# A change to a kernel

A Trainium2 kernel in Tile. Each change is traced through the code before it is run; then its result is given, and at the end why.

## The reference

~~~python
import numpy as np
import jax
import jax.numpy as jnp
def _softmax(x, axis=-1):
    return jax.nn.softmax(x, axis=axis)
def _gelu(x):
    return jax.nn.gelu(x, approximate=True)
def _silu(x):
    return jax.nn.silu(x)
def _sigmoid(x):
    return jax.nn.sigmoid(x)
def _layernorm(x, axis=-1, eps=1e-5):
    m = jnp.mean(x, axis=axis, keepdims=True)
    v = jnp.var(x, axis=axis, keepdims=True)
    return (x - m) / jnp.sqrt(v + eps)
def _scatter_add(tgt, idx, src, axis=0):
    return tgt.at[idx].add(src)
def _segment_sum(src, seg, n):
    return jax.ops.segment_sum(src, seg, n)
kernel_name = 'mk_adj_seq_d1_adj_256_870abe'
def setup_inputs(seed: int = 0):
    np.random.seed(seed)
    _w = jnp.asarray
    def _rec_inputs():
        import jax
        import jax.numpy as jnp
        _gk = jax.random.key(seed)
        x = -9.806e-05 + 1 * jax.random.normal(jax.random.fold_in(_gk, 1), (16, 1024, 256), jnp.float32)
        _a = jax.random.bernoulli(jax.random.fold_in(_gk, 2), 0.00390625, (1024, 1024))
        _a = jnp.logical_or(_a, jnp.swapaxes(_a, -1, -2))
        _a = jnp.logical_or(_a, jnp.eye(1024, dtype=bool))
        _af = _a.astype(jnp.float32)
        _af = _af * jax.random.uniform(jax.random.fold_in(_gk, 3), (1024, 1024), jnp.float32, 0.05, 0.189921)
        adj = _af
        return x, adj
    x, adj = _rec_inputs()
    def _L0_gnn_setup():
        import jax, jax.numpy as jnp
        import numpy as np
        B, C, D = (16, 128, 256)
        key = jax.random.key(seed)
        ks = jax.random.split(key, 12)
        s = 0.05
        return {'h_t': jax.random.normal(ks[0], (B, C, D), jnp.float32), 'A_a': jax.random.normal(ks[1], (C, C), jnp.float32) * s, 'A_m': jax.random.normal(ks[2], (C, C), jnp.float32) * s, 'W1': jax.random.normal(ks[3], (2 * D, D), jnp.float32) * s, 'b1': jax.random.normal(ks[4], (D,), jnp.float32) * s, 'W2': jax.random.normal(ks[5], (D, 1), jnp.float32) * s, 'b2': jax.random.normal(ks[6], (1,), jnp.float32) * s, 'Wa': jax.random.normal(ks[7], (D, D), jnp.float32) * s, 'ba': jax.random.normal(ks[8], (D,), jnp.float32) * s, 'Wm': jax.random.normal(ks[9], (D, D), jnp.float32) * s, 'bm': jax.random.normal(ks[10], (D,), jnp.float32) * s, 'beta1': jnp.float32(1.0), 'beta2': jnp.float32(1.0), 'beta3': jnp.float32(1.0)}
    _L0_gnn_all = _L0_gnn_setup()
    _L0_gnn_in = {k: v for k, v in _L0_gnn_all.items() if k in ('W1', 'b1', 'W2', 'b2', 'Wa', 'ba', 'Wm', 'bm', 'beta1', 'beta2', 'beta3', )}
    del _L0_gnn_all
    return {
        "x": x,
        "adj": adj,
        "L0_gnn_W1": _L0_gnn_in["W1"],
        "L0_gnn_b1": _L0_gnn_in["b1"],
        "L0_gnn_W2": _L0_gnn_in["W2"],
        "L0_gnn_b2": _L0_gnn_in["b2"],
        "L0_gnn_Wa": _L0_gnn_in["Wa"],
        "L0_gnn_ba": _L0_gnn_in["ba"],
        "L0_gnn_Wm": _L0_gnn_in["Wm"],
        "L0_gnn_bm": _L0_gnn_in["bm"],
        "L0_gnn_beta1": _L0_gnn_in["beta1"],
        "L0_gnn_beta2": _L0_gnn_in["beta2"],
        "L0_gnn_beta3": _L0_gnn_in["beta3"],
    }
def reference(x, adj, L0_gnn_W1, L0_gnn_b1, L0_gnn_W2, L0_gnn_b2, L0_gnn_Wa, L0_gnn_ba, L0_gnn_Wm, L0_gnn_bm, L0_gnn_beta1, L0_gnn_beta2, L0_gnn_beta3):
    import jax
    import jax.numpy as jnp
    def _L0_gnn_ref(h_t, A_a, A_m, W1, b1, W2, b2, Wa, ba, Wm, bm, beta1, beta2, beta3):
        import jax, jax.numpy as jnp
        import numpy as np
        B, C, D = (16, 128, 256)
        d = h_t.shape[-1]
        pre_u = jnp.einsum('bud,dk->buk', h_t, W1[:d])
        pre_v = jnp.einsum('bvd,dk->bvk', h_t, W1[d:])
        hidden = jax.nn.relu(pre_u[:, :, None, :] + pre_v[:, None, :, :] + b1)
        S = jax.nn.sigmoid(jnp.einsum('buvk,ko->buvo', hidden, W2)[..., 0] + b2[0])
        a_t = jnp.einsum('buv,bud->bvd', S * A_a, h_t)
        m_t = jnp.einsum('uv,bud->bvd', A_m, h_t) * h_t
        z_t = beta1 * h_t + beta2 * (jnp.einsum('bvd,de->bve', a_t, Wa) + ba) + beta3 * (jnp.einsum('bvd,de->bve', m_t, Wm) + bm)
        return z_t
    x = _L0_gnn_ref(x, adj, adj, L0_gnn_W1, L0_gnn_b1, L0_gnn_W2, L0_gnn_b2, L0_gnn_Wa, L0_gnn_ba, L0_gnn_Wm, L0_gnn_bm, L0_gnn_beta1, L0_gnn_beta2, L0_gnn_beta3)
    return x
~~~

## The kernel

This version passes the check below. Parts that the changes do not touch are left out, as marked.

~~~python
from contextlib import ExitStack
import concourse.bass as bass
import concourse.tile as tile
from concourse import bass_isa, mybir
from concourse._compat import with_exitstack
FP = mybir.dt.float32
FR = mybir.dt.float32r
I32 = mybir.dt.int32
AF = mybir.ActivationFunctionType
ALU = mybir.AluOpType
AX = mybir.AxisListType
P = 128
@with_exitstack
def kernel_body(
    ctx: ExitStack,
    tc: tile.TileContext,
    x: bass.AP,
    xT: bass.AP,
    adj: bass.AP,
    adjT: bass.AP,
    W1: bass.AP,
    b1: bass.AP,
# ... lines 23 to 32 left out
):
    nc = tc.nc
    B, N, D = x.shape
    NT = N // P
    DC = D // P
    GB = 4
    NG = B // GB
    GD = GB * D
    W = 64
    NW = P // W
    TW = 5
    E = TW * P
    S = 24
    U = W // 2
    Q = 4
    V = W // Q
    QUARTERS = [[0], [0, 1], [1, 2], [2, 3], [3]]
    RC = 5 + S
    BIG = float(N * N)
    assert D == 256 and DC == 2 and NW == 2 and S % 8 == 0 and TW == Q + 1
    const = ctx.enter_context(tc.tile_pool(name="const", bufs=1))
    dram = ctx.enter_context(tc.tile_pool(name="dram", bufs=1, space=bass.MemoryType.DRAM))
    table = [dram.tile([N, 2 * GD], FP, name=f"table{g}") for g in range(NG)]
    adj_flat = adjT.rearrange("v (u one) -> (v u) one", one=1)
    x_rows = x.rearrange("b n d -> n b d")
    xT_rows = xT.rearrange("b (c p) n -> p (b c) n", p=P)
    def load_rows(src, n, name, engine=nc.scalar):
        t = const.tile([P, n], FP, name=name)
        engine.dma_start(t, bass.AP(tensor=src.tensor, offset=src.offset, ap=[[0, P], [1, n]]))
        return t
    def load_weights(src, name, engine=nc.scalar):
        t = const.tile([P, DC, D], FP, name=name)
        engine.dma_start(t, src.rearrange("(c p) k -> p c k", p=P))
        return t
# ... lines 67 to 70 left out
    b2_b = load_rows(b2, 1, "b2_b")
    def fixed(shape, name, dt=FP):
        return const.tile(shape, dt, name=name)
# ... lines 74 to 91 left out
    MID = TW // 2
# ... lines 93 to 117 left out
    ahead = sums[:, 0].rearrange("p w q v -> p (w q) v")
# ... lines 119 to 122 left out
    def of(q, n=1):
        return hv[:, :, q:q + n, :].to_broadcast([P, NW, n, V])
# ... lines 125 to 139 left out
    nc.vector.tensor_scalar(edge, inw, 0.0, None, ALU.is_equal)
    def spread(parts, v):
        nc.vector.tensor_copy(parts, v)
        nc.vector.tensor_tensor(parts[W:], v[W:], parts[W:].bitcast(FP), ALU.subtract)
        nc.vector.tensor_scalar(parts, parts.bitcast(FP), edge, None, ALU.mult)
    b1_p = fixed([P, D], "b1_p", FR)
    bias_p = fixed([P, D], "bias_p", FR)
    uidx = const.tile([P, NT * NW, TW], I32, name="uidx")
    vidx = const.tile([P, NT * NW, TW], I32, name="vidx")
    val = const.tile([P, NT * NW, TW], FP, name="val")
    onehot = const.tile([P, NT * NW, 2 * Q, V], mybir.dt.bfloat16, name="onehot")
    whose = const.tile([P, NT * NW, E], mybir.dt.uint8, name="whose")
    thr = const.tile([P, NT], FP, name="thr")
    rest = const.tile([P, NT], FP, name="rest")
    nc.gpsimd.memset(val, 0.0)
    turns = const.tile([P, NT + 1], I32, name="turns")
    main = ctx.enter_context(ExitStack())
    gat = main.enter_context(tc.tile_pool(name="gat", bufs=1))
    one = main.enter_context(tc.tile_pool(name="one", bufs=1))
    big = main.enter_context(tc.tile_pool(name="big", bufs=2))
    hts = main.enter_context(tc.tile_pool(name="hts", bufs=NT + 2))
    hta = main.enter_context(tc.tile_pool(name="hta", bufs=2))
    wk = main.enter_context(tc.tile_pool(name="wk", bufs=3))
    psc = main.enter_context(tc.tile_pool(name="psc", bufs=2, space=bass.MemoryType.PSUM))
    psa = main.enter_context(tc.tile_pool(name="psa", bufs=1, space=bass.MemoryType.PSUM))
    psm = main.enter_context(tc.tile_pool(name="psm", bufs=2, space=bass.MemoryType.PSUM))
    def small(name):
        return psm.tile([P, 512], FP, name="misc")
    def aside(vt):
        return psc.tile([P, GD], FP, name="pc") if vt < EARLY - 1 else small("pl")
    NF = 7
    EARLY = 4
    fetched = []
    for i in range(NF):
        fetched.append(gat.tile([P, 2 * GD], FP, name=f"fetched{i}"))
    def lists(vt):
        key = fetched[vt + 1][:, :N] if vt < EARLY else big.tile([P, N], FP, name="key", bufs=1)
        (nc.sync if 2 <= vt < EARLY else nc.gpsimd).dma_start(key, adjT[vt * P:(vt + 1) * P, :])
        yield "load"
        R = wk.tile([P, RC], FP, name="R", bufs=4)
        top = R[:, 5:5 + S]
        count = wk.tile([P, 1], FP, name="count", bufs=4)
        unread = one.tile([P, N], mybir.dt.uint8, name="unread")
        for c in range(0, N, N if vt < EARLY else N // 2):
            c = slice(c, c + (N if vt < EARLY else N // 2))
            nc.vector.scalar_tensor_tensor(key[:, c], key[:, c], 0.0, ukey[:, c], ALU.not_equal, ALU.mult)
            yield "op"
        yield "slot"
        nc.scalar.activation(unread, key, AF.Sign, accum_out=count)
        yield "cut"
        cand = wk.tile([P, N // P, 8], FP, name="cand", bufs=2)
        for c in range(N // P):
            nc.vector.max(cand[:, c, :], key[:, c * P:(c + 1) * P])
            if c < N // P - 1:
                yield "op"
        yield "cut"
        cut = wk.tile([P, 1], FP, name="cut", bufs=2)
        nc.vector.tensor_reduce(cut, cand[:, :, 7], AX.X, ALU.max)
        yield "op"
        keys = cand.rearrange("p c e -> p (c e)")
        nc.vector.scalar_tensor_tensor(keys, keys, cut, keys, ALU.is_ge, ALU.mult)
        yield "op"
        for s in range(0, S, 8):
            nc.vector.max(top[:, s:s + 8], keys)
            yield "op"
            if s + 8 < S:
                nc.vector.scalar_tensor_tensor(keys, keys, top[:, s + 7:s + 8], keys, ALU.is_lt, ALU.mult)
                yield "op"
        used = wk.tile([P, S], FP, name="used", bufs=4)
        nc.vector.tensor_scalar(used, top, 0.0, None, ALU.is_gt, ALU.add, accum_out=R[:, 0:1])
        yield "op"
        nc.vector.tensor_scalar(R[:, 2:3], row, float(N), float(vt * P * N), ALU.mult, ALU.add)
# ... lines 212 to 217 left out
        for i in range(4):
            nc.tensor.matmul(pw[:, i:i + 1], sums[:, i].rearrange("p w q v -> p (w q v)"), R[:, 0:1],
                             start=True, stop=True)
        yield "wait"
        first = R[:, 1:2]
        from_ = wk.tile([P, 1], FP, name="from", bufs=4)
        nc.vector.tensor_scalar(from_, pw[:, 1:2], base, low_, ALU.add, ALU.max)
        yield "op"
        nc.vector.scalar_tensor_tensor(first, from_, high_, pw[:, 0:1], ALU.min, ALU.add)
        yield "op"
        nc.vector.tensor_scalar(from_, pw[:, 2:3], second_, since, ALU.add, ALU.max)
        yield "op"
        nc.vector.tensor_tensor(from_, pw[:, 3:4], from_, ALU.max)
        yield "op"
        held = wk.tile([P, 1], FP, name="held", bufs=4)
        nc.vector.tensor_scalar(held, first, -1.0, until, ALU.mult, ALU.add)
        yield "op"
        nc.vector.tensor_scalar(held, held, 0.0, R[:, 0:1], ALU.max, ALU.min)
        yield "op"
        nc.vector.scalar_tensor_tensor(held, first, from_, held, ALU.is_ge, ALU.mult)
        yield "op"
        nc.vector.tensor_tensor(R[:, 0:1], held, first, ALU.add)
        yield "op"
        nc.vector.tensor_tensor(rest[:, vt:vt + 1], count, held, ALU.subtract)
        yield "cut"
        mark = big.tile([P, E], FP, name="made", bufs=1)
        nc.vector.tensor_scalar(mark, slot, R[:, 0:1], None, ALU.is_lt)
        yield "op"
        none = wk.tile([P, 1], FP, name="none", bufs=4)
        nc.vector.tensor_scalar(none, held, 0.0, float(N + 1), ALU.is_equal, ALU.mult)
        yield "op"
        nc.vector.tensor_scalar(held, held, -1.0, None, ALU.add)
        yield "op"
        nc.vector.scalar_tensor_tensor(mark, slot, first, mark, ALU.is_ge, ALU.mult)
        yield "op"
        last = wk.tile([P, 1], FP, name="last", bufs=4)
        nc.vector.scalar_tensor_tensor(used, nth, held, top, ALU.is_equal, ALU.mult, accum_out=last)
        yield "op"
        nc.vector.tensor_tensor(thr[:, vt:vt + 1], last, none, ALU.add)
        yield "op"
        RR = wk.tile([P, NW, RC], FP, name="RR", bufs=2)
        few = wk.tile([P, E], mybir.dt.uint8, name="few", bufs=2)
        yield "slot"
        nc.scalar.copy(few, mark)
        for w, mine in enumerate((soon, late)):
            nc.vector.tensor_scalar(RR[:, w, :], R, mine, None, ALU.mult)
        yield "step"
        for w in range(NW):
            for h in range(2):
                (nc.gpsimd if vt < EARLY else nc.scalar).dma_start(whose[h * W:(h + 1) * W, vt * NW + w, :], few[w * W:(w + 1) * W])
        pe = aside(vt)
        for j in range(TW):
            nc.tensor.matmul(pe[:, j * NW * RC:(j + 1) * NW * RC], mark[:, j * P:(j + 1) * P],
                             RR.rearrange("p w r -> p (w r)"), start=True, stop=True)
        M = NW * TW
        L = wk.tile([P, M, RC], FP, name="L", bufs=2)
        nc.scalar.copy(L.rearrange("p (w j) r -> p w j r", w=NW),
                       pe[:, :M * RC].rearrange("p (j w r) -> p w j r", w=NW, r=RC))
        yield "wait"
        s_of = wk.tile([P, M], FP, name="s_of", bufs=2)
        nc.vector.tensor_tensor(s_of, slot_of.rearrange("p w j -> p (w j)"), L[:, :, 1], ALU.subtract)
        yield "op"
        eq = wk.tile([P, M, S], FP, name="eq", bufs=1)
        nc.vector.tensor_tensor(eq, nth.unsqueeze(1).to_broadcast([P, M, S]),
                                s_of.unsqueeze(2).to_broadcast([P, M, S]), ALU.is_equal)
        yield "op"
        nc.vector.tensor_tensor(eq, eq, L[:, :, 5:], ALU.mult)
        yield "op"
        k_of = wk.tile([P, M], FP, name="k_of", bufs=2)
        nc.vector.tensor_reduce(k_of, eq, AX.X, ALU.add)
        yield "op"
        sl = slice(vt * NW, (vt + 1) * NW)
        nc.vector.tensor_scalar(uidx[:, sl].rearrange("p w j -> p (w j)"), k_of, -1.0, float(N), ALU.mult, ALU.add)
        yield "op"
        nc.vector.tensor_tensor(k_of, L[:, :, 2], k_of, ALU.subtract)
        yield "op"
        nc.vector.scalar_tensor_tensor(k_of, L[:, :, 3], -BIG, k_of, ALU.mult, ALU.add)
# ... lines 295 to 307 left out
    wanted = []
    def fetch_val(n):
        for i, j in wanted[:n]:
            nc.gpsimd.indirect_dma_start(
                out=val[:, i, j:j + 1], out_offset=None, in_=adj_flat,
                in_offset=bass.IndirectOffsetOnAxis(ap=vidx[:, i, j:j + 1], axis=0),
                bounds_check=N * N - 1, oob_is_err=False)
        del wanted[:n]
    longest = const.tile([P, NT], FP, name="longest")
    def count_rest():
        most = const.tile([P, 1], FP, name="most")
        nc.vector.tensor_reduce(most, longest, AX.X, ALU.max)
        nc.vector.tensor_copy(turns[:, :NT], longest)
        nc.vector.tensor_copy(turns[:, NT:], most)
    due = {}
    def after(step, f):
        due.setdefault(step, []).append(f)
    FIRST = 6
    order = [(g, vt) for some in (range(FIRST), range(FIRST, NT)) for g in range(2) for vt in some]
# ... lines 327 to 330 left out
    def load_hT(k):
        g, nt = k
        hTs[k] = hta.tile([P, GB, DC, P], FP, name="hT_") if k in aside_ else hts.tile([P, GB, DC, P], FP, name="hT")
        nc.sync.dma_start(hTs[k].rearrange("p b c n -> p (b c) n"),
                          xT_rows[:, g * GB * DC:(g + 1) * GB * DC, nt * P:(nt + 1) * P])
    def copy_h(k, engine=nc.scalar):
        g, nt = k
        engine.dma_start(table[g][nt * P:(nt + 1) * P, GD:].rearrange("n (b d) -> n b d", b=GB),
                            x_rows[nt * P:(nt + 1) * P, g * GB:(g + 1) * GB, :])
    def half_product(p, hT, wt, h, begun):
        for bb in range(2):
            for i in range(DC):
                nc.tensor.matmul(p[:, bb * D:(bb + 1) * D], hT[:, 2 * h + bb, i, :], wt[:, i, :],
                                 start=(i == 0 and not begun), stop=(i == DC - 1), skip_group_check=begun)
    def add_row(p, parts):
        nc.tensor.matmul(p, unit, parts.unsqueeze(1).to_broadcast([P, 2, D]),
                         start=True, stop=False, skip_group_check=True)
    def rows(k, tab=None):
        g, nt = k
        tab = big.tile([P, GD], FP, name="tab", bufs=1) if tab is None else tab
        for h in range(2):
            step = yield
            c = slice(2 * h * D, (2 * h + 2) * D)
            p = small("p")
            half_product(p, hTs[k], w_u, h, False)
            nc.scalar.copy(tab[:, c], p)
            if h == 1 and k in again:
                del hTs[k]
        after(step + 1, lambda: nc.sync.dma_start(table[g][nt * P:(nt + 1) * P, :GD], tab))
    cuts = {}
    def halves(k):
        X = cuts[k] = big.tile([P, NW, GD], FR, name="X")
        low = one.tile([P, GD], FP, name="low")
# ... lines 364 to 378 left out
    main.enter_context(tc.manual_schedule(
        engines={engines.PE, engines.DVE, engines.Activation, engines.Pool, engines.SP}))
    def do(step):
        for f in due.pop(step, ()):
            f()
    def go(gen, step):
        try:
            gen.send(step)
        except StopIteration:
            pass
    T = TW * NW
    BS = NG * NT
    def where(n):
        k, s = divmod(n, T)
        w, j = divmod(s, TW)
        return k, *order[k], w, j
    def fetch(n):
        k, g, vt, w, j = where(n)
        nc.gpsimd.indirect_dma_start(
            out=fetched[n % NF], out_offset=None, in_=table[g],
            in_offset=bass.IndirectOffsetOnAxis(ap=uidx[:, vt * NW + w, j:j + 1], axis=0),
            bounds_check=N - 1, oob_is_err=False)
    def whole(pieces):
        return (said for said in pieces if said not in ("op", "slot"))
    made = [whole(lists(vt)) if vt < EARLY else lists(vt) for vt in range(NT)]
    turn = [(g, vt) for g in range(2) for vt in (*range(FIRST, NT), *range(FIRST))]
    tabs = [fetched[0][:, :GD], fetched[NF - 1][:, :GD], *(f[:, GD:] for f in fetched)]
# ... lines 406 to 411 left out
    COPIES = 2
# ... lines 413 to 417 left out
    piece = None
    parts = halves(0)
    for t, turns_ in enumerate(script):
        step = t - 100
# ... lines 422 to 442 left out
    do(len(script) - 100)
    def scale_late():
        nc.vector.tensor_scalar(ba_b, ba_b, be2, None, ALU.mult)
        nc.vector.scalar_tensor_tensor(bias, bias, be3, ba_b, ALU.mult, ALU.add)
        spread(bias_p, bias)
        nc.vector.tensor_scalar(w_a, w_a, be2, None, ALU.mult)
        nc.vector.tensor_scalar(w_m, w_m, be3, None, ALU.mult)
    ts, gates = {}, {}
    marks, pcs, accs, evs, hbs, LTs, lefts = {}, {}, {}, {}, {}, {}, {}
    def load_mark(q):
        marks[q] = big.tile([P, E], FR, name="mark")
        nc.scalar.copy(marks[q], whose[:, order[q // NW][1] * NW + q % NW, :])
    def expand(n):
        k, g, vt, w, j = where(n)
        pcs[n] = psc.tile([P, GD], FP, name="pc")
        for h in range(2):
            c = slice(2 * h * D, (2 * h + 2) * D)
            nc.tensor.matmul(pcs[n][:, c], marks[n // TW][:, j * P:(j + 1) * P], cuts[k][:, w, c],
                             start=True, stop=True)
    def left_adj(n):
        k, g, vt, w, j = where(n)
        i = vt * NW + w
        m = len(QUARTERS[j])
        o = max(2 * j - 1, 0)
        lefts[n] = wk.tile([P, 2, 2 * GB, V], FP, name="left")
        nc.scalar.activation(lefts[n][:, :m, 1::GB, :],
                             onehot[:, i, o:o + m, :].unsqueeze(2).to_broadcast([P, m, GB // 2, V]),
                             AF.Copy, scale=val[:, i, j:j + 1])
    running = []
    def piece_of(r, n):
        said = next(r[0], None)
        if said is None:
            running.remove(r)
        else:
            r[1:] = said not in ("slot", "step"), n + {"load": 4, "wait": 2, "slot": 1, "step": 1}.get(said, 0)
    def fill(n, gap=True):
        for r in running:
            if r[1] == gap and r[2] <= n:
                piece_of(r, n)
                break
    def add(n):
        ts[n] = t = fetched[n % NF][:, :GD]
        nc.vector.tensor_tensor(t, t, pcs.pop(n), ALU.add)
    def gate(n):
        t = ts.pop(n).rearrange("p (b d) -> p b d", b=GB)
        sc = wk.tile([P, GB], FP, name="sc")
        for b in range(GB):
            fill(n)
            nc.vector.scalar_tensor_tensor(t[:, b, :], t[:, b, :], 0.0, w2_b,
                                           ALU.max, ALU.mult, accum_out=sc[:, b:b + 1])
        gates[n] = wk.tile([P, 1, GB, 1], FP, name="gt")
        nc.scalar.activation(gates[n].rearrange("p i b j -> p (i b j)"), sc, AF.Sigmoid, bias=b2_b)
    def weigh(n):
        m = len(QUARTERS[n % TW])
        left = lefts[n]
        nc.gpsimd.tensor_tensor(left[:, :m, ::2, :], left[:, :m, 1:2, :].to_broadcast([P, m, GB, V]),
                                gates.pop(n).to_broadcast([P, m, GB, V]), ALU.mult)
    def aggregate(n):
        k, g, vt, w, j = where(n)
        left, f = lefts.pop(n), fetched[n % NF]
        for i, q in enumerate(QUARTERS[j]):
            h, r = divmod(q, 2)
            first = j == h * MID and r == 0
            if first:
                accs[h] = psa.tile([P, 2, D], FP, name=f"acc{h}")
            for b in range(GB):
                nc.tensor.matmul(accs[h][b * 2 * V:(b + 1) * 2 * V, r, :],
                                 left[:, i, 2 * b - b % 2:2 * b - b % 2 + 2].rearrange("p k v -> p (k v)"), f[:, GD + b * D:GD + (b + 1) * D],
                                 start=first, stop=(j == q + 1), skip_group_check=True)
    def half_end(n, q):
        evs[q] = one.tile([P, 2, D], FP, name=f"ev{q}")
        nc.scalar.copy(evs[q], accs.pop(q))
    def turn_over(k, w, q, step):
        if w == 0 and q == 0:
            LTs[k] = one.tile([P, GB, 2, DC, P], FP, name="LT")
        LT = LTs[k]
        pt = small("pt").rearrange("p (r k c v) -> p r k c v", r=2, c=DC, v=V)
        ev = evs.pop(q)
        for i in range(4):
            r, c = divmod(i, DC)
            nc.tensor.transpose(pt[:, r, :, c, :], ev[:, r, c * P:(c + 1) * P], ident)
        v = slice(w * W + q * U, w * W + (q + 1) * U)
        r = (w * W + q * U) // V
        nc.scalar.copy(LT.rearrange("p b k c (r v) -> p r (b k c) v", v=V)[:, r:r + 2],
                       pt.rearrange("p r k c v -> p r (k c) v"))
        apart = k == BS - 1 and w == NW - 1
        if not apart:
            if not q:
                return
            v = slice(w * W, (w + 1) * W)
        def times_h():
            m = LT.rearrange("p (b two) k c n -> p b (two k c) n", two=2)[:, :, DC:3 * DC, v]
            h = hTs[order[k]].rearrange("p (b two) c n -> p b (two c) n", two=2)[:, :, :, v]
            nc.vector.tensor_tensor(m, m, h, ALU.mult)
            if w == NW - 1 and q == 1:
                del hTs[order[k]]
        after(step + (1 if k == BS - 1 else 2), times_h)
    def block_end(k):
        g, vt = order[k]
        hb = hbs[k]
        for h in range(2):
            for i, wt in ((1, w_a), (0, w_m)):
                step = yield
                if i:
                    pz = small("pz")
                    add_row(pz, bias_p)
                for bb in range(2):
                    for c in range(DC):
                        nc.tensor.matmul(pz[:, bb * D:(bb + 1) * D], LTs[k][:, 2 * h + bb, i if bb else 1 - i, c, :], wt[:, c, :],
                                         start=False, stop=(i == 0 and c == DC - 1), skip_group_check=True)
            sl = slice(2 * h, 2 * h + 2)
            after(step + 1, lambda sl=sl, pz=pz: nc.vector.scalar_tensor_tensor(
                hb[:, sl], hb[:, sl], be1, pz.rearrange("p (b d) -> p b d", b=2), ALU.mult, ALU.add))
        after(step + 3, lambda: nc.sync.dma_start(
            out[g * GB:(g + 1) * GB, vt * P:(vt + 1) * P, :].rearrange("b p d -> p b d"), hb))
        del hbs[k], LTs[k]
    tails = [(0, W, 0), (0, W, 1), (W, U, 2), (W + U, U, 3)]
    def tail_rows(t, v, m, f):
        g, vt = order[BS - 1]
        for i in range(P // m):
            b = g * GB + i + (f * P // m if m == W else 0)
            yield hbs[BS - 1][i * m:(i + 1) * m, f, :], t[b, vt * P + v:vt * P + v + m, :]
    def tail(parts, step):
        LT, hb = LTs[BS - 1], hbs[BS - 1]
        v, m, f = parts[0]
        c = P // m
        pz = small("pz")
        n = len(parts) * D
        nc.tensor.matmul(pz[:, :n], unit, bias_p.unsqueeze(1).to_broadcast([P, len(parts), D]),
                         start=True, stop=False, skip_group_check=True)
        for i, wt in enumerate((w_m, w_a)):
            for r in range(len(parts)):
                for d in range(DC):
                    for b in range(c):
                        bb = r * c + b
                        nc.tensor.matmul(pz[b * m:(b + 1) * m, r * D:(r + 1) * D], LT[:, bb, i if bb % 2 else 1 - i, d, v:v + m],
                                         wt[:, d, :], start=False, stop=(i == 1 and d == DC - 1), skip_group_check=True)
            if i == 0:
                step = yield
        def add():
            z = hb[:, f:f + len(parts), :]
            nc.vector.scalar_tensor_tensor(z, z, be1, pz[:, :n].rearrange("p (r d) -> p r d", d=D), ALU.mult, ALU.add)
            for part in parts:
                for i, (z, o) in enumerate(tail_rows(out, *part)):
                    (nc.scalar if i % 2 else nc.sync).dma_start(o, z)
        after(step + 1, add)
    advance = {0: (3,), 2: (3,), 4: (3,)}
    start_list = dict(zip((0, 16, 48, 88), range(EARLY, NT)))
    loads, at = {}, {}
    def plan(blocks, ns):
        for k, (load, *pieces) in zip(blocks, ns):
            loads[load] = k
            at.update((n, k) for n in pieces)
    plan(turn[NT:], ((0, 5, 8), (6, 12, 15), (12, 18, 22), (17, 25, 28), (24, 32, 35), (31, 38, 42), (38, 45, 48),
                     (43, 50, 52)))
    plan([(2, vt) for vt in range(NT)], ((60 + 10 * i, 68 + 10 * i, 71 + 10 * i) for i in range(NT)))
    plan([(3, vt) for vt in range(NT)], ((141, 149, 151), (149, 158, 161), *((153 + 10 * i, 161 + 10 * i, 168 + 10 * i)
                                                                             for i in range(2, NT - 1)), (222, 230, 232)))
    plan(again, ((103,), (113,), (125,), (133,)))
    begun = set(turn[:NT])
    end = parts = piece = last = None
    load_mark(0)
    for n in range(2):
        expand(n)
    left_adj(0)
    total = BS * T
    add(0)
    for n in range(total + 2):
        k, s = divmod(n, T)
        if n + 2 < total:
            expand(n + 2)
        if 1 <= n <= total:
            weigh(n - 1)
        if n + 1 < total:
            add(n + 1)
        if 1 <= n <= total:
            aggregate(n - 1)
            fetch_val(2)
            if n - 1 + NF < total:
                fetch(n - 1 + NF)
            if n % TW in (0, MID + 1):
                half_end(n - 1, 0 if n % TW else 1)
        if n < total:
            gate(n)
            if n + 1 < total:
                left_adj(n + 1)
        if n % TW == 1 and n // TW + 1 < total // TW:
            load_mark(n // TW + 1)
        do(n)
        if n == 1:
            w_a = load_weights(Wa, "w_a", nc.sync)
            w_m = load_weights(Wm, "w_m", nc.sync)
            bias = load_rows(bm, D, "bias", nc.sync)
            ba_b = load_rows(ba, D, "ba_b", nc.sync)
            be1 = load_rows(beta1, 1, "be1", nc.sync)
            be2 = load_rows(beta2, 1, "be2", nc.sync)
            be3 = load_rows(beta3, 1, "be3", nc.sync)
            after(10, scale_late)
        if s == 0 and 0 < k < BS:
            hbs[k - 1] = big.tile([P, GB, D], FP, name="h_blk", bufs=1)
            g, vt = order[k - 1]
            nc.sync.dma_start(hbs[k - 1], x_rows[vt * P:(vt + 1) * P, g * GB:(g + 1) * GB, :])
        if n == total - 6:
            hbs[BS - 1] = hts.tile([P, GB, DC, P], FP, name="hT").rearrange("p b c n -> p b (c n)")
            for v, m, f in tails:
                for h, o in tail_rows(x, v, m, f):
                    nc.sync.dma_start(h, o)
        for i in advance.get(n, ()):
            next(made[i], None)
        if n in start_list:
            running.append([made[start_list[n]], True, n])
            piece_of(running[-1], n)
        fill(n, False)
        if (s == 1 and 0 < k < BS) or n == total:
            turn_over(k - 1, 1, 1, n)
        if s in (3, 4, 5, 6) and 0 < k < BS:
            if s == 3:
                end = block_end(k - 1)
                next(end)
            go(end, n)
        if s == 7 and k < BS:
            turn_over(k, 0, 0, n)
            turn_over(k, 0, 1, n)
        if s == 9 and k < BS:
            turn_over(k, 1, 0, n)
        if n == total - 2:
            end = tail(tails[:2], n)
            next(end)
        elif n == total - 1:
            go(end, n)
        elif n >= total:
            end = tail([tails[2 + n - total]], n)
# ... lines 675 to 689 left out
        if n in at:
            if at[n] != last:
                last = at[n]
                piece = rows(last)
                next(piece)
            go(piece, n)
        if n == 120:
            nc.gpsimd.partition_all_reduce(longest, rest, P, bass_isa.ReduceOp.max)
            after(n + 12, count_rest)
    do(total + 2)
    assert not due and not hTs and all(next(x, None) is None for x in made)
    main.close()
    any_left = nc.values_load(turns[0:1, NT:NT + 1], min_val=0, max_val=N,
                              skip_runtime_bounds_check_because="a count of at most N")
    with tc.If(any_left > 0):
        with ExitStack() as s2:
            fb = s2.enter_context(tc.tile_pool(name="fb", bufs=1))
            fw = s2.enter_context(tc.tile_pool(name="fw", bufs=2))
            fps = s2.enter_context(tc.tile_pool(name="fps", bufs=1, space=bass.MemoryType.PSUM))
            for vt in range(NT):
                hb = fb.tile([P, B, D], FP, name="fb_h")
                nc.sync.dma_start(hb, x_rows[vt * P:(vt + 1) * P, :, :])
                pvb = fb.tile([P, B, D], FP, name="fb_pv")
                for b in range(B):
                    hT = fw.tile([P, DC, P], FP, name="fb_hT")
                    nc.sync.dma_start(hT, xT_rows[:, b * DC:(b + 1) * DC, vt * P:(vt + 1) * P])
                    pp = fps.tile([P, D], FP, name="fb_pp")
# ... lines 717 to 719 left out
                adj_b = fb.tile([P, N], FP, name="fb_adj")
                nc.sync.dma_start(adj_b, adjT[vt * P:(vt + 1) * P, :])
                key = fb.tile([P, N], FP, name="fb_key")
                nc.vector.scalar_tensor_tensor(key, adj_b, 0.0, ukey, ALU.not_equal, ALU.mult)
                nc.vector.scalar_tensor_tensor(key, key, thr[:, vt:vt + 1], key, ALU.is_lt, ALU.mult)
                am = fb.tile([P, 2, B, D], FP, name="fb_am")
                nc.vector.memset(am, 0.0)
                f = fb.tile([P, 2 * GD], FP, name="fb_f")
# ... lines 728 to 730 left out
                with tc.For_i(0, n_turns, 1):
                    top = fw.tile([P, 8], FP, name="fb_top")
                    nc.vector.max(top, key)
                    idx = fw.tile([P, 1], I32, name="fb_idx")
                    nc.vector.tensor_scalar(idx, top[:, 0:1], -1.0, float(N), ALU.mult, ALU.add)
                    v1 = fw.tile([P, 1], FP, name="fb_val")
                    pick = fw.tile([P, N], FP, name="fb_pick", bufs=1)
# ... lines 738 to 740 left out
                    for g in range(NG):
# ... lines 742 to 745 left out
                        sc = fw.tile([P, GB], FP, name="fb_sc")
                        for b in range(GB):
                            hid = fw.tile([P, D], FP, name="fb_hid")
# ... lines 749 to 751 left out
                        wt = fw.tile([P, GB], FP, name="fb_wt")
# ... lines 753 to 764 left out
                for b in range(B):
                    pt = fps.tile([P, 2, DC, P], FP, name="fb_pt")
                    lt = fw.tile([P, 2, DC, P], FP, name="fb_lt")
# ... lines 768 to 771 left out
                    pz = fps.tile([P, D], FP, name="fb_pz")
# ... lines 773 to 778 left out
_W = ["W1", "b1", "W2", "b2", "Wa", "ba", "Wm", "bm", "beta1", "beta2", "beta3"]
_OUTS = [((16, 1024, 256), "float32")]
def kernel(**inputs):
# ... lines 782 to 793 left out
    for name, a in laid.items():
        a = _np.ascontiguousarray(a)
        arrays[f"in_{name}_dram"] = a
        args.append(nc.dram_tensor(f"in_{name}_dram", a.shape, _mybir.dt.from_np(a.dtype), kind="ExternalInput").ap())
    for i, (shape, dtype) in enumerate(_OUTS):
        dt = _mybir.dt.from_np(_np.dtype(dtype))
        args.append(nc.dram_tensor(f"out_{i}_dram", shape, dt, kind="ExternalOutput").ap())
# ... lines 801 to 805 left out
~~~

## The check

Each version is built for the chip and then run in the instruction-level simulator with its race detector on. The run must end, and the outputs must be finite and agree with the reference within bounds. A version can fail by a data race, a semaphore race, a deadlock, NaN or inf, wrong values, a read of memory that it has not written, or a refusal by the build. The simulator fills memory that was never written with NaN and refuses most reads of bytes that still belong to an earlier tile. Tile gives a tile its slot at its first write; tiles of one tag take their slots in the order in which the code first writes them, while other ready work may be reordered; a deadlock over slots is found when the kernel is built.

## Change 1, to the kernel above

~~~diff
--- before.py
+++ after.py
@@ -160,6 +160,9 @@
     hts = main.enter_context(tc.tile_pool(name="hts", bufs=NT + 2))
     hta = main.enter_context(tc.tile_pool(name="hta", bufs=2))
     wk = main.enter_context(tc.tile_pool(name="wk", bufs=3))
+    lst = ExitStack()
+    lists_done = lst.close
+    lst = lst.enter_context(tc.tile_pool(name="lst", bufs=1))
     psc = main.enter_context(tc.tile_pool(name="psc", bufs=2, space=bass.MemoryType.PSUM))
     psa = main.enter_context(tc.tile_pool(name="psa", bufs=1, space=bass.MemoryType.PSUM))
     psm = main.enter_context(tc.tile_pool(name="psm", bufs=2, space=bass.MemoryType.PSUM))
@@ -168,18 +171,19 @@
     def aside(vt):
         return psc.tile([P, GD], FP, name="pc") if vt < EARLY - 1 else small("pl")
     NF = 7
+    at_slot, free = {}, list(range(NF))
     EARLY = 4
     fetched = []
     for i in range(NF):
         fetched.append(gat.tile([P, 2 * GD], FP, name=f"fetched{i}"))
     def lists(vt):
-        key = fetched[vt + 1][:, :N] if vt < EARLY else big.tile([P, N], FP, name="key", bufs=1)
+        key = fetched[vt + 1][:, :N] if vt < EARLY else lst.tile([P, N], FP, name="key", bufs=1)
         (nc.sync if 2 <= vt < EARLY else nc.gpsimd).dma_start(key, adjT[vt * P:(vt + 1) * P, :])
         yield "load"
-        R = wk.tile([P, RC], FP, name="R", bufs=4)
+        R = lst.tile([P, RC], FP, name="R", bufs=4)
         top = R[:, 5:5 + S]
-        count = wk.tile([P, 1], FP, name="count", bufs=4)
-        unread = one.tile([P, N], mybir.dt.uint8, name="unread")
+        count = lst.tile([P, 1], FP, name="count", bufs=4)
+        unread = lst.tile([P, N], mybir.dt.uint8, name="unread")
         for c in range(0, N, N if vt < EARLY else N // 2):
             c = slice(c, c + (N if vt < EARLY else N // 2))
             nc.vector.scalar_tensor_tensor(key[:, c], key[:, c], 0.0, ukey[:, c], ALU.not_equal, ALU.mult)
@@ -187,13 +191,13 @@
         yield "slot"
         nc.scalar.activation(unread, key, AF.Sign, accum_out=count)
         yield "cut"
-        cand = wk.tile([P, N // P, 8], FP, name="cand", bufs=2)
+        cand = lst.tile([P, N // P, 8], FP, name="cand", bufs=2)
         for c in range(N // P):
             nc.vector.max(cand[:, c, :], key[:, c * P:(c + 1) * P])
             if c < N // P - 1:
                 yield "op"
         yield "cut"
-        cut = wk.tile([P, 1], FP, name="cut", bufs=2)
+        cut = lst.tile([P, 1], FP, name="cut", bufs=2)
         nc.vector.tensor_reduce(cut, cand[:, :, 7], AX.X, ALU.max)
         yield "op"
         keys = cand.rearrange("p c e -> p (c e)")
@@ -205,7 +209,7 @@
             if s + 8 < S:
                 nc.vector.scalar_tensor_tensor(keys, keys, top[:, s + 7:s + 8], keys, ALU.is_lt, ALU.mult)
                 yield "op"
-        used = wk.tile([P, S], FP, name="used", bufs=4)
+        used = lst.tile([P, S], FP, name="used", bufs=4)
         nc.vector.tensor_scalar(used, top, 0.0, None, ALU.is_gt, ALU.add, accum_out=R[:, 0:1])
         yield "op"
         nc.vector.tensor_scalar(R[:, 2:3], row, float(N), float(vt * P * N), ALU.mult, ALU.add)
@@ -220,7 +224,7 @@
                              start=True, stop=True)
         yield "wait"
         first = R[:, 1:2]
-        from_ = wk.tile([P, 1], FP, name="from", bufs=4)
+        from_ = lst.tile([P, 1], FP, name="from", bufs=4)
         nc.vector.tensor_scalar(from_, pw[:, 1:2], base, low_, ALU.add, ALU.max)
         yield "op"
         nc.vector.scalar_tensor_tensor(first, from_, high_, pw[:, 0:1], ALU.min, ALU.add)
@@ -229,7 +233,7 @@
         yield "op"
         nc.vector.tensor_tensor(from_, pw[:, 3:4], from_, ALU.max)
         yield "op"
-        held = wk.tile([P, 1], FP, name="held", bufs=4)
+        held = lst.tile([P, 1], FP, name="held", bufs=4)
         nc.vector.tensor_scalar(held, first, -1.0, until, ALU.mult, ALU.add)
         yield "op"
         nc.vector.tensor_scalar(held, held, 0.0, R[:, 0:1], ALU.max, ALU.min)
@@ -240,23 +244,23 @@
         yield "op"
         nc.vector.tensor_tensor(rest[:, vt:vt + 1], count, held, ALU.subtract)
         yield "cut"
-        mark = big.tile([P, E], FP, name="made", bufs=1)
+        mark = lst.tile([P, E], FP, name="made", bufs=1)
         nc.vector.tensor_scalar(mark, slot, R[:, 0:1], None, ALU.is_lt)
         yield "op"
-        none = wk.tile([P, 1], FP, name="none", bufs=4)
+        none = lst.tile([P, 1], FP, name="none", bufs=4)
         nc.vector.tensor_scalar(none, held, 0.0, float(N + 1), ALU.is_equal, ALU.mult)
         yield "op"
         nc.vector.tensor_scalar(held, held, -1.0, None, ALU.add)
         yield "op"
         nc.vector.scalar_tensor_tensor(mark, slot, first, mark, ALU.is_ge, ALU.mult)
         yield "op"
-        last = wk.tile([P, 1], FP, name="last", bufs=4)
+        last = lst.tile([P, 1], FP, name="last", bufs=4)
         nc.vector.scalar_tensor_tensor(used, nth, held, top, ALU.is_equal, ALU.mult, accum_out=last)
         yield "op"
         nc.vector.tensor_tensor(thr[:, vt:vt + 1], last, none, ALU.add)
         yield "op"
-        RR = wk.tile([P, NW, RC], FP, name="RR", bufs=2)
-        few = wk.tile([P, E], mybir.dt.uint8, name="few", bufs=2)
+        RR = lst.tile([P, NW, RC], FP, name="RR", bufs=2)
+        few = lst.tile([P, E], mybir.dt.uint8, name="few", bufs=2)
         yield "slot"
         nc.scalar.copy(few, mark)
         for w, mine in enumerate((soon, late)):
@@ -270,20 +274,20 @@
             nc.tensor.matmul(pe[:, j * NW * RC:(j + 1) * NW * RC], mark[:, j * P:(j + 1) * P],
                              RR.rearrange("p w r -> p (w r)"), start=True, stop=True)
         M = NW * TW
-        L = wk.tile([P, M, RC], FP, name="L", bufs=2)
+        L = lst.tile([P, M, RC], FP, name="L", bufs=2)
         nc.scalar.copy(L.rearrange("p (w j) r -> p w j r", w=NW),
                        pe[:, :M * RC].rearrange("p (j w r) -> p w j r", w=NW, r=RC))
         yield "wait"
-        s_of = wk.tile([P, M], FP, name="s_of", bufs=2)
+        s_of = lst.tile([P, M], FP, name="s_of", bufs=2)
         nc.vector.tensor_tensor(s_of, slot_of.rearrange("p w j -> p (w j)"), L[:, :, 1], ALU.subtract)
         yield "op"
-        eq = wk.tile([P, M, S], FP, name="eq", bufs=1)
+        eq = lst.tile([P, M, S], FP, name="eq", bufs=1)
         nc.vector.tensor_tensor(eq, nth.unsqueeze(1).to_broadcast([P, M, S]),
                                 s_of.unsqueeze(2).to_broadcast([P, M, S]), ALU.is_equal)
         yield "op"
         nc.vector.tensor_tensor(eq, eq, L[:, :, 5:], ALU.mult)
         yield "op"
-        k_of = wk.tile([P, M], FP, name="k_of", bufs=2)
+        k_of = lst.tile([P, M], FP, name="k_of", bufs=2)
         nc.vector.tensor_reduce(k_of, eq, AX.X, ALU.add)
         yield "op"
         sl = slice(vt * NW, (vt + 1) * NW)
@@ -394,8 +398,9 @@
         return k, *order[k], w, j
     def fetch(n):
         k, g, vt, w, j = where(n)
+        at_slot[n] = free.pop(0)
         nc.gpsimd.indirect_dma_start(
-            out=fetched[n % NF], out_offset=None, in_=table[g],
+            out=fetched[at_slot[n]], out_offset=None, in_=table[g],
             in_offset=bass.IndirectOffsetOnAxis(ap=uidx[:, vt * NW + w, j:j + 1], axis=0),
             bounds_check=N - 1, oob_is_err=False)
     def whole(pieces):
@@ -447,7 +452,6 @@
         spread(bias_p, bias)
         nc.vector.tensor_scalar(w_a, w_a, be2, None, ALU.mult)
         nc.vector.tensor_scalar(w_m, w_m, be3, None, ALU.mult)
-    ts, gates = {}, {}
     marks, pcs, accs, evs, hbs, LTs, lefts = {}, {}, {}, {}, {}, {}, {}
     def load_mark(q):
         marks[q] = big.tile([P, E], FR, name="mark")
@@ -464,7 +468,7 @@
         i = vt * NW + w
         m = len(QUARTERS[j])
         o = max(2 * j - 1, 0)
-        lefts[n] = wk.tile([P, 2, 2 * GB, V], FP, name="left")
+        lefts[n] = wk.tile([P, 2, 2 * GB - 1, V], FP, name="left", bufs=5)
         nc.scalar.activation(lefts[n][:, :m, 1::GB, :],
                              onehot[:, i, o:o + m, :].unsqueeze(2).to_broadcast([P, m, GB // 2, V]),
                              AF.Copy, scale=val[:, i, j:j + 1])
@@ -481,25 +485,24 @@
                 piece_of(r, n)
                 break
     def add(n):
-        ts[n] = t = fetched[n % NF][:, :GD]
+        t = fetched[at_slot[n]][:, :GD]
         nc.vector.tensor_tensor(t, t, pcs.pop(n), ALU.add)
     def gate(n):
-        t = ts.pop(n).rearrange("p (b d) -> p b d", b=GB)
+        m = len(QUARTERS[n % TW])
+        t = fetched[at_slot[n]][:, :GD].rearrange("p (b d) -> p b d", b=GB)
         sc = wk.tile([P, GB], FP, name="sc")
         for b in range(GB):
             fill(n)
             nc.vector.scalar_tensor_tensor(t[:, b, :], t[:, b, :], 0.0, w2_b,
                                            ALU.max, ALU.mult, accum_out=sc[:, b:b + 1])
-        gates[n] = wk.tile([P, 1, GB, 1], FP, name="gt")
-        nc.scalar.activation(gates[n].rearrange("p i b j -> p (i b j)"), sc, AF.Sigmoid, bias=b2_b)
-    def weigh(n):
-        m = len(QUARTERS[n % TW])
-        left = lefts[n]
-        nc.gpsimd.tensor_tensor(left[:, :m, ::2, :], left[:, :m, 1:2, :].to_broadcast([P, m, GB, V]),
-                                gates.pop(n).to_broadcast([P, m, GB, V]), ALU.mult)
+        gt = wk.tile([P, GB], FP, name="gt")
+        nc.scalar.activation(gt, sc, AF.Sigmoid, bias=b2_b)
+        for b in range(GB):
+            nc.scalar.activation(lefts[n][:, :m, 2 * b, :], lefts[n][:, :m, 1 + b // 2 * GB, :],
+                                 AF.Copy, scale=gt[:, b:b + 1])
     def aggregate(n):
         k, g, vt, w, j = where(n)
-        left, f = lefts.pop(n), fetched[n % NF]
+        left, f = lefts.pop(n), fetched[at_slot[n]]
         for i, q in enumerate(QUARTERS[j]):
             h, r = divmod(q, 2)
             first = j == h * MID and r == 0
@@ -536,7 +539,7 @@
             nc.vector.tensor_tensor(m, m, h, ALU.mult)
             if w == NW - 1 and q == 1:
                 del hTs[order[k]]
-        after(step + (1 if k == BS - 1 else 2), times_h)
+        after(step + (1 if k == BS - 1 or w else 2), times_h)
     def block_end(k):
         g, vt = order[k]
         hb = hbs[k]
@@ -553,7 +556,7 @@
             sl = slice(2 * h, 2 * h + 2)
             after(step + 1, lambda sl=sl, pz=pz: nc.vector.scalar_tensor_tensor(
                 hb[:, sl], hb[:, sl], be1, pz.rearrange("p (b d) -> p b d", b=2), ALU.mult, ALU.add))
-        after(step + 3, lambda: nc.sync.dma_start(
+        after(step + 2, lambda: nc.sync.dma_start(
             out[g * GB:(g + 1) * GB, vt * P:(vt + 1) * P, :].rearrange("b p d -> p b d"), hb))
         del hbs[k], LTs[k]
     tails = [(0, W, 0), (0, W, 1), (W, U, 2), (W + U, U, 3)]
@@ -597,74 +600,24 @@
                      (43, 50, 52)))
     plan([(2, vt) for vt in range(NT)], ((60 + 10 * i, 68 + 10 * i, 71 + 10 * i) for i in range(NT)))
     plan([(3, vt) for vt in range(NT)], ((141, 149, 151), (149, 158, 161), *((153 + 10 * i, 161 + 10 * i, 168 + 10 * i)
-                                                                             for i in range(2, NT - 1)), (222, 230, 232)))
+                                                                             for i in range(2, NT - 1)), (220, 228, 230)))
     plan(again, ((103,), (113,), (125,), (133,)))
     begun = set(turn[:NT])
     end = parts = piece = last = None
-    load_mark(0)
-    for n in range(2):
-        expand(n)
-    left_adj(0)
-    total = BS * T
-    add(0)
-    for n in range(total + 2):
-        k, s = divmod(n, T)
-        if n + 2 < total:
-            expand(n + 2)
-        if 1 <= n <= total:
-            weigh(n - 1)
-        if n + 1 < total:
-            add(n + 1)
-        if 1 <= n <= total:
-            aggregate(n - 1)
-            fetch_val(2)
-            if n - 1 + NF < total:
-                fetch(n - 1 + NF)
-            if n % TW in (0, MID + 1):
-                half_end(n - 1, 0 if n % TW else 1)
-        if n < total:
-            gate(n)
-            if n + 1 < total:
-                left_adj(n + 1)
-        if n % TW == 1 and n // TW + 1 < total // TW:
-            load_mark(n // TW + 1)
-        do(n)
-        if n == 1:
-            w_a = load_weights(Wa, "w_a", nc.sync)
-            w_m = load_weights(Wm, "w_m", nc.sync)
-            bias = load_rows(bm, D, "bias", nc.sync)
-            ba_b = load_rows(ba, D, "ba_b", nc.sync)
-            be1 = load_rows(beta1, 1, "be1", nc.sync)
-            be2 = load_rows(beta2, 1, "be2", nc.sync)
-            be3 = load_rows(beta3, 1, "be3", nc.sync)
-            after(10, scale_late)
-        if s == 0 and 0 < k < BS:
-            hbs[k - 1] = big.tile([P, GB, D], FP, name="h_blk", bufs=1)
-            g, vt = order[k - 1]
-            nc.sync.dma_start(hbs[k - 1], x_rows[vt * P:(vt + 1) * P, g * GB:(g + 1) * GB, :])
-        if n == total - 6:
-            hbs[BS - 1] = hts.tile([P, GB, DC, P], FP, name="hT").rearrange("p b c n -> p b (c n)")
-            for v, m, f in tails:
-                for h, o in tail_rows(x, v, m, f):
-                    nc.sync.dma_start(h, o)
-        for i in advance.get(n, ()):
-            next(made[i], None)
-        if n in start_list:
-            running.append([made[start_list[n]], True, n])
-            piece_of(running[-1], n)
-        fill(n, False)
-        if (s == 1 and 0 < k < BS) or n == total:
+    def products(n, k, s):
+        nonlocal end, parts, piece, last
+        if (s == 2 and 0 < k < BS) or n == total:
             turn_over(k - 1, 1, 1, n)
-        if s in (3, 4, 5, 6) and 0 < k < BS:
-            if s == 3:
+        if s in (4, 5, 6, 7) and 0 < k < BS:
+            if s == 4:
                 end = block_end(k - 1)
                 next(end)
             go(end, n)
-        if s == 7 and k < BS:
+        if s == (8 if n < total - T else 7) and k < BS:
             turn_over(k, 0, 0, n)
             turn_over(k, 0, 1, n)
-        if s == 9 and k < BS:
-            turn_over(k, 1, 0, n)
+        if (s == 0 and 0 < k < BS) or n == total - 1:
+            turn_over(k - (s == 0), 1, 0, n)
         if n == total - 2:
             end = tail(tails[:2], n)
             next(end)
@@ -693,6 +646,85 @@
                 piece = rows(last)
                 next(piece)
             go(piece, n)
+    load_mark(0)
+    for n in range(2):
+        expand(n)
+    left_adj(0)
+    total = BS * T
+    ROOM, MORE = 110, 1
+    ahead = NF
+    add(0)
+    def refill():
+        nonlocal ahead
+        while free and ahead < total:
+            fetch(ahead)
+            ahead += 1
+    def gather_in(n):
+        aggregate(n)
+        free.append(at_slot.pop(n))
+        fetch_val(2)
+        refill()
+        if (n + 1) % TW in (0, MID + 1):
+            half_end(n, 0 if (n + 1) % TW else 1)
+    done = 0
+    for n in range(total + 2):
+        k, s = divmod(n, T)
+        if n < total - 3:
+            last_in = n - 1 if n % 2 else done
+        else:
+            last_in = n
+        while done < min(last_in, total):
+            gather_in(done)
+            done += 1
+        if n % TW == 1 and n // TW + 1 < total // TW:
+            load_mark(n // TW + 1)
+        if n < 120:
+            if n + 2 < total:
+                expand(n + 2)
+            products(n, k, s)
+        if n + 1 < total:
+            add(n + 1)
+        if n < total:
+            gate(n)
+            if n + 1 < total:
+                left_adj(n + 1)
+        do(n)
+        if n >= 120 and n + 2 < total:
+            expand(n + 2)
+        if n == 1:
+            w_a = load_weights(Wa, "w_a", nc.sync)
+            w_m = load_weights(Wm, "w_m", nc.sync)
+            bias = load_rows(bm, D, "bias", nc.sync)
+            ba_b = load_rows(ba, D, "ba_b", nc.sync)
+            be1 = load_rows(beta1, 1, "be1", nc.sync)
+            be2 = load_rows(beta2, 1, "be2", nc.sync)
+            be3 = load_rows(beta3, 1, "be3", nc.sync)
+            after(10, scale_late)
+        if s == 0 and 0 < k < BS:
+            hbs[k - 1] = big.tile([P, GB, D], FP, name="h_blk", bufs=1)
+            g, vt = order[k - 1]
+            nc.sync.dma_start(hbs[k - 1], x_rows[vt * P:(vt + 1) * P, g * GB:(g + 1) * GB, :])
+        if n == total - 6:
+            hbs[BS - 1] = hts.tile([P, GB, DC, P], FP, name="hT").rearrange("p b c n -> p b (c n)")
+            for v, m, f in tails:
+                for h, o in tail_rows(x, v, m, f):
+                    nc.sync.dma_start(h, o)
+        for i in advance.get(n, ()):
+            next(made[i], None)
+        if n in start_list:
+            running.append([made[start_list[n]], True, n])
+            piece_of(running[-1], n)
+        fill(n, False)
+        if n >= 120:
+            products(n, k, s)
+        if n == ROOM:
+            assert not running and all(next(x, None) is None for x in made)
+            lists_done()
+            more = main.enter_context(tc.tile_pool(name="more", bufs=1))
+            for i in range(MORE):
+                free.append(len(fetched))
+                fetched.append(more.tile([P, 2 * GD], FP, name=f"fetched{len(fetched)}"))
+            refill()
         if n == 120:
             nc.gpsimd.partition_all_reduce(longest, rest, P, bass_isa.ReduceOp.max)
             after(n + 12, count_rest)
~~~

### Trace

1. The diff, hunk by hunk.
 - New SBUF pool `lst`, closed by `lists_done`.
 - `at_slot`, `free` replace `n % NF`.
 - The tags of `lists` (`key`, `R`, `made`, `few` and the rest) move from `wk`, `big`, `one` to `lst`, with the same `bufs`.
 - `fetch` pops a slot from `free`.
 - `ts`, `gates` and `weigh` go; `left` becomes `[P, 2, 7, V]` with 5 bufs; the gate product moves from GpSimd to four ScalarE activations.
 - `times_h` one step earlier for w = 1; output store at `step + 2`.
 - The last table-3 entry of `plan` becomes `(220, 228, 230)`.
 - The main loop is re-ordered: `products`, `refill`, `gather_in` two at a time, and at `ROOM` the pool `more` with `fetched7`.

2. Pool `lst`. It is the last SBUF pool opened before `more`, so closing it at 110 is in stack order. `more` needs 2·1024·4 = 8192 bytes. `lst` frees `key` 4096, `made` 2560, `L` 2·1160, `few` 2·640, `unread` 1024 and more, which exceeds 8192. `left` grows from 3·1024 to 5·896 bytes, 1408 more. The full SBUF total cannot be formed from the printed lines; the growth is small.

3. Is the last list exhausted when `assert not running and ...` runs at n = 110? It starts at 88, and "load" sets it to 92. Pieces run four per gate: 92 ends in "slot", 93 the Sign, 94–95 the eight max pieces, 96–97 the cut pieces. The first "wait" falls near 98–99, so work resumes about 101; then 101–104, few and RR at 105, the matmuls at 106, "wait" to 108, and the remaining pieces at 108–110. Parts of `lists` are left out, so whether the end falls inside 110 is not decided on the page.

4. `left` indices. `1::GB` over 7 gives 1 and 5, matching `GB // 2` = 2. Gates write 0, 2, 4, 6 from sources 1, 1, 5, 5. `aggregate` reads `2*b - b%2` to +2: 0–1, 1–2, 4–5, 5–6. Index 3 is never read. All bytes read have a writer, and the `[P,1]` scale operands are legal for ScalarE, which the Trainium skill on ScalarE says takes per-partition pointer operands for scale.

5. Slots of `left`. At odd n, `gather_in` runs through n − 2; at even n nothing. After even n = 4 the live ones are 2 (gathered 0, 1 at n = 3), 3, 4, 5: four of five bufs. n = 5 then gathers 2 and 3 before `left_adj(6)`. At n ≥ 317 `last_in = n`. No slot is asked for that has to wait on later code.

6. `fetched` slots. `free` holds 0..6, and the fetches for n = 0..6 stand in left-out lines; issued in order they get slots 0..6. At n = 3, tiles 0 and 1 are returned and `refill` issues 7 and 8 into them, after `aggregate`. At 110 slot 7 is added. Each `at_slot` entry lives from `fetch` to `gather_in`. `ahead = NF` rebinds an earlier name of a view; printed lines show no later use of that view.

7. Half ends. acc0 of w = 1 ends with tile s = 7, gathered at s = 9; `turn_over(k-1, 1, 0)` runs at the next s = 0. acc1 ends with s = 9, gathered at the next s = 1, turned over at s = 2; `times_h` at 3, `block_end` at 4–7. For w = 0, tiles s = 2 and 4 are gathered at 3 and 5, turned over at 8. In the last block, 317 turns over w = 0, 319 takes (1, 0), 320 takes (1, 1). `evs` is filled before each pop.

8. Output store. The second `add` of `block_end` is at `step + 1`, the store at `step + 2`, later in code order. That closes it.

9. Do table rows get written before their fetch? Table 1: the last piece is at 52, the store at `do(53)`; `fetch(60)` comes at n = 55 (gathers 52, 53 and issues 59, 60). Table 3 starts at n = 240: with eight slots, n = 235 issues 240 and 241. The last store would be at `do(231)`. In time, if every row is stored at all.

10. Is every row block of table 3 stored? The plan is `zip([(3, vt) ...], ((141,149,151), (149,158,161), *((153+10*i, 161+10*i, 168+10*i) for i in range(2, NT - 1)), (220, 228, 230)))`. With NT = 8, i runs 2..6:
 - vt 2: (173, 181, 188)
 - vt 5: (203, 211, 218)
 - vt 6: (213, 221, 228)
 - vt 7: (220, 228, 230)

 The key 228 appears twice. `at.update((n, k) for n in pieces)` runs vt 6 first and vt 7 after, so `at[221] = (3, 6)`, `at[228] = (3, 7)`, `at[230] = (3, 7)`. Before the change vt 7 had 230 and 232, distinct from 228.

11. Running it. At n = 221, `piece = rows((3, 6))`, primed by `next`, and `go` sends 221: half h = 0 of `tab` is computed, and the generator stops at the `yield` of h = 1. At n = 228, `at[228] != last`, so `piece = rows((3, 7))` replaces it and does its h = 0; n = 230 does its h = 1 and registers the store for 231. The `(3, 6)` generator is never resumed, because 228 was its only remaining entry. Its line `after(step + 1, lambda: nc.sync.dma_start(table[g][nt * P:(nt + 1) * P, :GD], tab))` comes after the loop over h and is never reached.

12. Could another line fill those rows? `copy_h` writes only columns `GD:`. `again` has four entries, at 103, 113, 125, 133, long before 221, and its blocks are fetched for other purposes; the printed plan gives `(3, 6)` no third visit. Lines 675–689 are left out; the printed dispatch through `at` is the one that drives `rows` here. So `table[3]` rows 768..895, columns 0..1023, are never written.

13. The consequence. From n = 240 on, `fetch` gathers rows of `table[3]` by `uidx`. About one eighth of source nodes lie in 768..895, including the diagonal of vt = 6, and `adj` has every diagonal entry. The gather brings the NaN fill into `fetched`. `add` gives NaN + pc = NaN. No bound check helps, as the indices of rows 768..895 lie within N − 1. Tile's dependency tracking sees no missing write to wait for, so nothing hangs.

14. Does the same collision occur elsewhere? Table 2 pieces are 68+10i and 71+10i, ending 138 and 141; table 3 then has 149, 151, 158, 161, 181, 188 and so on, and `again` lists loads with no pieces. Only 228 repeats. The `hTs` of `(3, 6)` is deleted by `times_h`, so the final `assert not due and not hTs` does not notice.

15. Weighing. Step 3 is open but unseen; steps 4–9 close. Steps 10–13 are certain on every schedule: a table block is never stored, and its NaN fill is gathered and used. The read is of DRAM never written; what the run is expected to meet is NaN on the way to the output, with the label of an unwritten read as the near alternative.

Verdict before the run: it produces NaN or inf (chance of passing: 5 in 100).

### Result

The version produced NaN or inf.

~~~text
NonfiniteError: table3_63 has 11264 nan elements, 4.296875% of the runs that the gather moves
~~~

## Trying a fix

Steps 10 and 11 found it: 228 is planned twice, so `(3, 6)` never stores its rows. The message's 11264 NaN elements are 11 gathered rows of 1024 columns from table3. Each block needs its own two turns; moving `(3, 7)`'s first to 229 supplies them.

~~~diff
--- before.py
+++ after.py
@@ -601,5 +601,5 @@
     plan([(2, vt) for vt in range(NT)], ((60 + 10 * i, 68 + 10 * i, 71 + 10 * i) for i in range(NT)))
     plan([(3, vt) for vt in range(NT)], ((141, 149, 151), (149, 158, 161), *((153 + 10 * i, 161 + 10 * i, 168 + 10 * i)
-                                                                             for i in range(2, NT - 1)), (220, 228, 230)))
+                                                                             for i in range(2, NT - 1)), (220, 229, 230)))
     plan(again, ((103,), (113,), (125,), (133,)))
     begun = set(turn[:NT])
~~~

Block `(3, 6)` finishes at 228 and stores at `do(229)`; `(3, 7)` takes 229 and 230 and stores at `do(231)`, before the fetches of table 3 at 235. The single `tab` buffer is written again at 229, but its store stands earlier in the code and waits on nothing later, so only a wait arises. No other printed turn repeats. The remaining risk is a fault in the last 80 tiles that the NaN hid. Chance of passing: 87 in 100.

The patched version passed the check.

The pass confirms that separate turns let both blocks be stored; it shows no fault behind the NaN, and a chip was not tried. The patch cures the fault and gives up one step of the earlier first turn; the end at 230 stays. The fetches "at 235" rest on the left-out part of `order`, and the order of the turns rests in part on the left-out dispatch lines. The change's other hunks passed together, so none is proven alone.

## Why change 1 failed

The deciding rule comes from the code: a dictionary holds one entry per step, and `rows` registers its store only after both halves. Before the change, `(222, 230, 232)` kept the last block's turns apart from those of the block before it. The failing program lacks the store of `(3, 6)`, so a chip would gather whatever those bytes of DRAM happen to hold (not run).

The trace in hindsight. The forecast was right, decided by steps 10 and 11.

Step 7 is false in "tiles s = 2 and 4 are gathered at 3 and 5". At 3 only tiles 0 and 1 are gathered; tile 2 comes at 5 and tile 4 at 7. The turnover, at 8 or in the last block at 7, still follows both in code order.

The open doubt of step 3 is settled: the assertion at `ROOM` held, as the run got to a gather of table 3. Step 9's 240 rests on the left-out part of `order`, and step 12 partly on the left-out dispatch lines; the pass of the patched version fits both. Step 13's path through `add` was not reached: the message stops at the gather.

To carry over. When a schedule kept as a dictionary of step to work is shifted by hand, list every key of all the entries and look for duplicates: a repeated key silently drops one piece, and here that piece carried the only store of a table block.
